# A change to a kernel

A Trainium2 kernel in raw Bass. Each change is traced through the code before it is run; then its result is given, and at the end why.

## The inputs

From the reference program:

~~~python
kernel_name = 'mk_decoder_postln_d1_seqx_r4_506d6e'
~~~

The reference program's inputs, by name, type and shape:

~~~text
x: float32 [32, 128, 256]
ctx_1024: float32 [32, 128, 256]
L0_attn_W_xproj: float32 [96, 256]
L0_attn_W_dt: float32 [256, 64]
L0_attn_b_dt: float32 [256]
L0_attn_A_log: float32 [256, 16]
L0_xattn_Wq: float32 [256, 256]
L0_xattn_Wk: float32 [256, 256]
L0_xattn_Wv: float32 [256, 256]
L0_xattn_Wo: float32 [256, 256]
L0_xattn_ln_gamma: float32 [256]
L0_xattn_ln_beta: float32 [256]
L0_ffn_Wg: float32 [256, 8]
L0_ffn_W1: float32 [8, 256, 1024]
L0_ffn_b1: float32 [8, 1024]
L0_ffn_W2: float32 [8, 1024, 256]
L0_ffn_b2: float32 [8, 256]
~~~

## The kernel

This version passes the check below. Parts that the changes do not touch are left out, as marked.

~~~python
from contextlib import ExitStack
import numpy as np
import concourse.bass as bass
from concourse import mybir
F32 = mybir.dt.float32
BF16 = mybir.dt.bfloat16
F32R = mybir.dt.float32r
I32 = mybir.dt.int32
ALU = mybir.AluOpType
ACT = mybir.ActivationFunctionType
AX = mybir.AxisListType
ds = bass.ds
P = 128
BATCH, SEQ, D = 32, 128, 256
T = BATCH * SEQ
KH = D // P
NT = T // P
NS, R = 16, 64
HEADS, DK = 16, 16
EXPERTS, FF = 8, 1024
TOPK = min(max(int(T * 2 / EXPERTS), 1), T)
EPS = 1e-5
ROW = D + EXPERTS
GB = 4
# ... lines 25 to 42 left out
    def sb(self, name, shape, dt=F32):
        return self.ctx.enter_context(self.nc.sbuf_tensor(f"{self.tag}_{name}", shape, dt))
    def ps(self, name, shape, dt=F32):
        return self.ctx.enter_context(self.nc.psum_tensor(f"{self.tag}_{name}_ps", shape, dt))
    def sem(self, name):
        return self.ctx.enter_context(self.nc.semaphore(f"{self.tag}_{name}"))
def scan_phase(nc, x1, ident, xT_dram, w_proj_dram, w_bc_dram, w_dt_dram, b_dt_dram, a_log_dram, sel_dram):
    with ExitStack() as ctx:
# ... lines 51 to 78 left out
        mean = s.sb("mean", [P, GB])
        var = s.sb("var", [P, GB])
        ln_var = s.sb("ln_var", [P, GB])
        rstd = s.sb("rstd", [P, GB])
# ... lines 83 to 113 left out
        turned = s.sem("turned")
# ... lines 115 to 118 left out
        normed = s.sem("normed")
        consts = 7
        with nc.Block() as block:
# ... lines 122 to 233 left out
            def _(act):
# ... lines 235 to 259 left out
                def decays(par, q, n):
                    act.wait_ge(scanned, q + 1)
                    for k in range(KH):
                        act.activation(decay[:, n % RING, k, :, 1:SEQ], delta[par][:, k, :, 1:SEQ], ACT.Exp,
                                       scale=a_neg[:, k, n:n + 1]).then_inc(decay_ready, 1)
# ... lines 265 to 325 left out
            def _(dve):
                def split(i, par):
# ... lines 328 to 334 left out
                    dve.tensor_tensor(bcs[par][64:96, :], bc_rest[64:96, :], bc_mid[64:96, :], ALU.subtract).then_inc(bc_step, 1)
# ... lines 336 to 338 left out
                def step_inputs(i, par):
                    g = 2 * i + par
                    dve.wait_ge(delta_ready, g + 1)
                    dve.tensor_tensor(dx[par][:], delta[par][:].rearrange("p k b t -> p k (b t)"), xT[par][:], ALU.mult).then_inc(dx_ready, 1)
                def drives(i, par, n):
# ... lines 344 to 349 left out
                    dve.tensor_tensor(drive[:, n % RING, :, :], dx[par][:],
                                      b_ps[n % 2][:].unsqueeze(1).broadcast_to([P, KH, GT]), ALU.mult).then_inc(drive_ready, 1)
                def scan(q, n):
# ... lines 353 to 355 left out
                    dve.tensor_tensor_scan(state[:, n % RING, :, :].rearrange("p k t -> p (k t)"),
                                           decay[:, n % RING, :, :, :].rearrange("p k b t -> p (k b t)"),
                                           drive[:, n % RING, :, :].rearrange("p k t -> p (k t)"),
                                           0.0, ALU.mult, ALU.add).then_inc(scanned, 1)
                def statistics(g):
                    dve.wait_ge(turned, g + 2)
# ... lines 362 to 365 left out
                def normalise(g):
# ... lines 367 to 371 left out
                    last.then_inc(normed, 1)
# ... lines 373 to 394 left out
                dve.tensor_scalar(a_neg[:], a_exp[:], -1.0, None, ALU.mult).then_inc(a_ready, 1)
# ... lines 396 to 406 left out
            def _(pool):
                def step_sizes(i, par, first=False):
# ... lines 409 to 413 left out
                    pool.tensor_tensor(delta[par][:].rearrange("p k b t -> p k (b t)"), z_log[:], z_pos[:], ALU.add).then_inc(delta_ready, 1)
                def outputs(q, n):
# ... lines 416 to 418 left out
                    pool.tensor_tensor(hc[:, n % RING, :, :], state[:, n % RING, :, :],
                                       c_sb[:, n % RING, :].unsqueeze(1).broadcast_to([P, KH, GT]), ALU.mult).then_inc(hc_ready, 1)
# ... lines 421 to 438 left out
class Seq:
    def __init__(self, pair, offset):
        self.pair, self.offset = pair, offset
        self.parity = offset % 2
        self.half = pair + offset // 2
        self.b = 2 * pair + offset
    def plus(self, n):
        return Seq(self.pair, self.offset + n)
def since(eng, sem, count):
# ... lines 448 to 454 stand in the diff
        w_kv = s.sb("w_kv", [P, KH, 2 * D])
        w_o = s.sb("w_o", [P, KH, D])
        w_g = s.sb("w_g", [P, KH, EXPERTS])
        norm = s.sb("norm", [P, 2, KH])
        even_odd = s.sb("even_odd", [P, 2])
        affine = s.sb("affine", [P, 2, 2, KH])
        pick = s.sb("pick", [P, HEADS, P], BF16)
# ... lines 462 to 464 left out
        ctxT = [s.sb(f"ctxT{i}", [P, KH, P]) for i in range(2)]
# ... lines 466 to 487 left out
        o_part = s.sb("o_part", [P, 4, 1])
        o_mean = s.sb("o_mean", [P, 1])
# ... lines 490 to 496 stand in the diff
        ident_bf = s.sb("ident_bf", [P, P], BF16)
        turn_ps = s.ps("turn", [P, 512])
# ... lines 499 to 504 left out
                 "st_ready exp_done pv_done inv_ready mix_ready mix_turned mixT_ready o_ready res_ready o_stats_ready o_moments "
                 "o_lnv_ready o_rstd_ready x2_ready x2_turned x2T_ready g_ready g_exp_ready g_den_ready gate_ready").split()
# ... lines 507 to 513 stand in the diff
            step(Seq(0, -1), "XA")
            step(Seq(0, 0), "XAB")
            step(Seq(0, 1), "XABC")
            with eng.Fori(0, LOOPED) as i:
                step(Seq(i, 2), "XABCD")
                step(Seq(i, 3), "XABCD")
            step(Seq(0, NT - 2), "ABCD")
            step(Seq(0, NT - 1), "BCD")
            step(Seq(0, NT), "CD")
            step(Seq(0, NT + 1), "D")
        with nc.Block() as block:
            @block.sync
            def _(sp):
# ... lines 527 to 530 left out
                def load_ctx(q):
                    since(sp, m["kv_ready"], q.b - 1)
                    sp.dma_start(ctxT[q.parity][:], ctxT_dram[:, :, ds(q.b * SEQ, SEQ)]).then_inc(ctx_loaded[q.parity], 16)
# ... lines 534 to 538 left out
                def store(q):
                    sp.wait_ge(m["gate_ready"], q.b + 1)
                    sp.dma_start(table_dram[ds(q.b * SEQ, SEQ), :], row[q.parity][:]).then_inc(row_stored[q.parity], 16)
                    sp.dma_start(acc_dram[ds(q.b * SEQ, SEQ), :], row[q.parity][:, 0:D]).then_inc(row_stored[q.parity], 16)
                def step(q, stages):
                    if "A" in stages:
                        load_ctx(q.plus(1))
                    if "D" in stages:
                        store(q.plus(-2))
                    if "A" in stages:
# ... lines 549 to 556 stand in the diff
                    pool.memset(v1[i][:], 1.0).then_inc(m["set_up"], 1)
                    pool.memset(qz[i][:], 0.0).then_inc(m["set_up"], 1)
                pool.memset(eps[:], EPS).then_inc(m["set_up"], 1)
                pool.memset(neg_top[:], 0.0).then_inc(m["set_up"], 1)
                pool.tensor_copy(ident_bf[:], ident[:]).then_inc(m["set_up"], 1)
                def copy_x1(q):
                    since(pool, m["x1_turned"], q.b - 1)
                    pool.tensor_copy(x1b[q.parity][:], x1[:, ds(GB + q.b, 1), :].rearrange("p o d -> p (o d)")).then_inc(m["x1b_ready"], 1)
# ... lines 565 to 577 left out
            def _(pe):
# ... lines 579 to 631 left out
                def mix_values(q, pair):
# ... lines 633 to 635 left out
                    if pair % 2 == 0:
                        pe.wait_ge(m["exp_done"], 4 * q.b + pair // 2 + 1)
# ... lines 638 to 652 left out
                def turn_x2(q):
                    pe.wait_ge(m["x2_ready"], q.b + 1)
                    pe.wait_ge(m["x1T_ready"], min(q.b + 4, NT) if isinstance(q.b, int) else q.b + 4)
# ... lines 656 to 714 left out
            def _(act):
# ... lines 716 to 724 left out
                def scale_qk(q):
                    act.wait_ge(m["qkn_turned"], q.b + 1)
                    for k in range(KH):
                        for e in range(2):
                            act.activation(qT[q.parity][:, k, e, :], turn_ps[:, k * P:(k + 1) * P], ACT.Identity,
                                           bias=affine[:, 1, e, k:k + 1], scale=affine[:, 0, e, k:k + 1])
                        c = (KH + k) * P
                        last = act.activation(kT[q.parity][:, k, :], turn_ps[:, c:c + P], ACT.Identity,
                                              bias=norm[:, 1, k:k + 1], scale=norm[:, 0, k:k + 1])
# ... lines 734 to 737 left out
                def exps(q, j):
# ... lines 739 to 741 left out
                    act.activation(prob[q.parity][:, 4 * j:4 * j + 4, :].rearrange("p h q -> p (h q)"), s_ps[j][:], ACT.Exp,
                                   scale=DK ** -0.5).then_inc(m["exp_done"], 1)
# ... lines 744 to 774 left out
            def _(dve):
# ... lines 776 to 782 left out
                def normalise_qk(q):
# ... lines 784 to 786 left out
                    dve.tensor_scalar(qkn[:, 1, :], kv_ps[:, 0:D], qk_mean[:, 1:2], qk_rstd[:, 1:2], ALU.subtract,
                                      ALU.mult).then_inc(m["qkn_ready"], 1)
# ... lines 789 to 795 left out
                def negate(q):
                    dve.wait_ge(m["top_done"], 4 * (q.b + 1))
                    dve.tensor_scalar(neg_top[:, :, 0:4], top[:].rearrange("p (j h) -> p j h", h=4), -1.0, None, ALU.mult).then_inc(m["neg_ready"], 1)
                def divide(q):
# ... lines 800 to 803 left out
                    dve.tensor_tensor(mix[:], pv[:, :, 0:DK], inv_sum[:].unsqueeze(2).broadcast_to([P, HEADS, DK]),
                                      ALU.mult).then_inc(m["mix_ready"], 1)
                def residual(q):
                    dve.wait_ge(m["o_ready"], q.b + 1)
                    dve.tensor_tensor(res[:], o_ps[:, D:2 * D], x1[:, ds(GB + q.b, 1), :].rearrange("p o d -> p (o d)"),
                                      ALU.add).then_inc(m["res_ready"], 1)
# ... lines 810 to 812 left out
                def normalise(q):
                    dve.wait_ge(m["o_rstd_ready"], q.b + 1)
                    since(dve, row_stored[q.parity], 32 * q.half)
                    dve.tensor_scalar(row[q.parity][:, 0:D], res[:], o_mean[:, 0:1], o_rstd[:, 0:1], ALU.subtract,
                                      ALU.mult).then_inc(m["x2_ready"], 1)
                def sigmoid(q):
                    dve.wait_ge(m["g_exp_ready"], q.b + 1)
                    dve.tensor_scalar(g_den[:], g_exp[:], 1.0, None, ALU.add).then_inc(m["g_den_ready"], 1)
                    dve.wait_ge(m["g_den_ready"], q.b + 1)
                    dve.reciprocal(row[q.parity][:, D:D + EXPERTS], g_den[:])
                    dve.reciprocal(gate_all[:, q.parity, :, ds(q.half, 1)].rearrange("p e o -> p (e o)"), g_den[:]).then_inc(m["gate_ready"], 1)
# ... lines 824 to 845 left out
                for i in range(2):
                    for e in range(2):
                        dve.tensor_scalar(affine[:, i, e, :], norm[:, i, :], even_odd[:, e:e + 1], None, ALU.mult).then_inc(m["affine_ready"], 1)
# ... lines 849 to 853 left out
        self.bits_i = s.sb("bits_i", list(bits_i.shape), I32)
        self.bits_f = s.sb("bits_f", list(bits_f.shape))
        self.same = s.sb("same", [P, P])
        self.before = s.sb("before", [P, P])
        self.iota = s.sb("iota", [P, 32])
        self.place = s.sb("place", [P, 1 + 2 * 16])
        self.loaded = s.sem("choice_loaded")
        self.count = 16 * len(self.drams)
# ... lines 862 to 864 left out
class Weights:
# ... lines 866 to 868 left out
        self.w1 = s.sb("w1", [P, KH * FF])
        self.w2 = s.sb("w2", [P, FF // P * D])
# ... lines 871 to 879 left out
    def piece(self, number, parity):
        first = number < self.PIECES
        stage, hi, lo, loaded, ready = ((self.w1, self.w1_hi, self.w1_lo, self.w1_loaded, self.w1_ready) if first else
                                        (self.w2, self.w2_hi, self.w2_lo, self.w2_loaded, self.w2_ready))
        c = slice(number % self.PIECES * self.PIECE, (number % self.PIECES + 1) * self.PIECE)
        return stage[:, c], hi[parity][:, c], lo[parity][:, c], loaded, ready
    def round(self, act, pair, parity, number):
        stage, hi, _, loaded, _ = self.piece(number, parity)
        act.wait_ge(loaded, 16 * (2 * pair + parity + 1))
        act.activation(hi, stage, ACT.Copy).then_inc(self.w_high, 1)
    def rest(self, engine, pair, parity, number):
# ... lines 891 to 900 stand in the diff
    with ExitStack() as ctx:
        s = Scope(nc, ctx, "choose")
        bits_i, bits_f, same, before, place = const.bits_i, const.bits_f, const.same, const.before, const.place
        same_bf = s.sb("same_bf", [P, P], BF16)
        iota_bf = s.sb("iota_bf", [P, LO], BF16)
        tile_bf = s.sb("tile_bf", [P, 2 * CH], BF16)
        gate = s.sb("gate", [P, J])
        hit = s.sb("hit", [P, 3, J])
        count = s.sb("count", [P, 3], BF16)
        reach = s.sb("reach", [P, 3])
        digit = s.sb("digit", [P, 1])
        limit = s.sb("limit", [P, 1], I32)
        base = s.sb("base", [P, 3], I32)
        trial = s.sb("trial", [P, 3], I32)
        gain = s.sb("gain", [P, 1], I32)
# ... lines 916 to 930 left out
        turned = s.sb("turned", [P, 2, M], BF16)
        hi_hot = s.sb("hi_hot", [P, M, HI], BF16)
        lo_hot = s.sb("lo_hot", [P, M, LO], BF16)
        lo_val = s.sb("lo_val", [P, M, 2, LO], BF16)
        tiles = s.sb("tiles", [P, EXPERTS, 2, LO])
        token = s.sb("token", [HI, EXPERTS, LO], I32)
        gate_ps = s.ps("gate", [P, J])
        count_ps = s.ps("count", [P, 4])
# ... lines 939 to 942 left out
        counted = s.sem("counted")
        totalled = s.sem("totalled")
        stepped = s.sem("stepped")
        chain = s.sem("chain")
# ... lines 947 to 949 left out
        starts2_ready = s.sem("starts2_ready")
        parts_turned = s.sem("parts_turned")
# ... lines 952 to 965 stand in the diff
            @block.tensor
            def _(pe):
                for par in range(2):
                    last = pe.transpose(gate_ps[:, par * P:(par + 1) * P], gate_all[:, par, :, :].rearrange("p e c -> p (e c)"), ident[:])
# ... lines 970 to 978 stand in the diff
                pe.matmul(count_ps[:, 1:2], before[:], cum[:, J - 1:J], start=True, stop=True).then_inc(starts_ready, 1)
                pe.wait_ge(stage, 8)
                pe.matmul(count_ps[:, 2:3], before[:], cum2[:, J - 1:J], start=True, stop=True).then_inc(starts2_ready, 1)
                pe.wait_ge(stage, 13)
                for h in range(2):
                    for par in range(2):
                        c = (2 * h + par) * P
                        last = pe.transpose(turn_ps[:, c:c + P], part_f[:, h, par * P:(par + 1) * P], ident[:])
# ... lines 987 to 993 stand in the diff
                            last = pe.matmul(list_ps[:, e, :], hi_hot[:, col, :], lo_val[:, col, :, :],
                                             start=(par == 0 and c == 0), stop=(par == 1 and c == CH - 1))
                last.then_inc(list_ready, 1)
            @block.gpsimd
            def _(pool):
                pool.wait_ge(const.loaded, const.count)
                pool.tensor_copy(same_bf[:], same[:]).then_inc(started, 1)
                pool.tensor_copy(iota_bf[:], const.iota[:]).then_inc(started, 1)
                pool.tensor_copy(tile_bf[:], place[:, 1:1 + 2 * CH]).then_inc(started, 1)
# ... lines 1003 to 1008 stand in the diff
                    weights.round(act, 0, 0, number)
            @block.vector
            def _(dve):
                dve.memset(limit[:], 0)
                dve.wait_ge(const.loaded, const.count)
# ... lines 1014 to 1034 stand in the diff
                dve.wait_ge(started, 5)
                dve.tensor_tensor_scan(cum[:], ones[:], equal[:], 0.0, ALU.mult, ALU.add).then_inc(stage, 1)
                dve.wait_ge(above_summed, 1)
                dve.wait_ge(starts_ready, 1)
                dve.tensor_scalar(room[:], count_ps[:, 0:1], -1.0, float(TOPK), ALU.mult, ALU.add)
                dve.tensor_copy(start[:], count_ps[:, 1:2]).then_inc(stage, 1)
                dve.wait_ge(stage, 5)
                dve.tensor_scalar(taken[:], cum[:], start[:, 0:1], room[:, 0:1], ALU.add, ALU.is_le).then_inc(stage, 1)
                dve.wait_ge(stage, 6)
                dve.tensor_tensor(equal[:], equal[:], taken[:], ALU.mult).then_inc(stage, 1)
                dve.wait_ge(stage, 7)
                dve.tensor_tensor(chosen[:], above[:], equal[:], ALU.add).then_inc(started, 1)
                dve.wait_ge(started, 6)
                dve.tensor_tensor_scan(cum2[:], ones[:], chosen[:], 0.0, ALU.mult, ALU.add).then_inc(stage, 1)
                dve.wait_ge(starts2_ready, 1)
                dve.tensor_copy(start2[:], count_ps[:, 2:3]).then_inc(stage, 1)
                dve.wait_ge(stage, 9)
                dve.scalar_tensor_tensor(slot[:], cum2[:], start2[:, 0:1], chosen[:], ALU.add, ALU.mult).then_inc(stage, 1)
                dve.wait_ge(stage, 10)
                dve.tensor_scalar(slot_i[:], slot[:], -1.0, None, ALU.add).then_inc(stage, 1)
                dve.wait_ge(stage, 11)
                dve.tensor_scalar(part_i[:, 0, :], slot_i[:], 5, None, ALU.arith_shift_right)
                dve.tensor_scalar(part_i[:, 1, :], slot_i[:], LO - 1, None, ALU.bitwise_and).then_inc(stage, 1)
                dve.wait_ge(stage, 12)
                dve.tensor_copy(part_f[:], part_i[:]).then_inc(stage, 1)
# ... lines 1060 to 1082 stand in the diff
                dve.scalar_tensor_tensor(token[:], tiles[:HI, :, 1, :], float(P), tiles[:HI, :, 0, :], ALU.mult, ALU.add).then_inc(token_ready, 1)
class Half:
    def __init__(self, pair, number):
        self.pair, self.number = pair + number // 4, number % 4
        self.parity = self.number // 2
        self.part = self.number % 2
        self.expert = 2 * self.pair + self.parity
        self.u = 4 * self.pair + self.number
    def plus(self, n):
        return Half(self.pair, self.number + n)
def expert_phase(nc, ident, weights, lists_dram, table_dram, acc_dram, w1_dram, b1_dram, w2_dram, b2_dram):
    FT = FF // P
    ST = TOPK // P
    HS = ST // 2
# ... lines 1097 to 1100 left out
    with ExitStack() as ctx:
        s = Scope(nc, ctx, "expert")
        lists = s.sb("lists", [P, EXPERTS, ST], I32)
# ... lines 1104 to 1109 left out
        gate = [s.sb(f"gate{i}", [P, ST]) for i in range(2)]
# ... lines 1111 to 1115 left out
        rows = [s.sb(f"rows{i}", [P, HS, D]) for i in range(2)]
        h_ps = [s.ps(f"h{i}", [P, W]) for i in range(2)]
        o_ps = [s.ps(f"o{i}", [P, 2 * D]) for i in range(4)]
        t_ps = [s.ps(f"t{i}", [P, W]) for i in range(2)]
# ... lines 1120 to 1126 stand in the diff
        turned = s.sem("turned")
        x_high = s.sem("x_high")
# ... lines 1129 to 1150 left out
        with nc.Block() as block:
            @block.sync
            def _(sp):
                sp.dma_start(lists[:], lists_dram.rearrange("e (p s) -> p e s", s=ST)).then_inc(lists_loaded, 16)
                def load(pair, par, first=False):
                    e = 2 * pair + par
                    if not (first and par == 0):
                        sp.wait_ge(w1_ready, PIECES * e)
                        sp.dma_start(weights.w1[:], w1_dram[ds(e, 1)].rearrange("o p a b -> (o p) (a b)")).then_inc(weights.w1_loaded, 16)
                        sp.wait_ge(w2_ready, PIECES * e)
                        sp.dma_start(weights.w2[:], w2_dram[ds(e, 1)].rearrange("o p a b -> (o p) (a b)")).then_inc(weights.w2_loaded, 16)
                    if not first:
                        sp.wait_ge(gelu_done, 2 * FT * (e - 1))
                    sp.dma_start(b1[par][:], b1_dram[ds(e, 1)].rearrange("o p a -> (o p) a")).then_inc(b1_loaded[par], 16)
                    if not first:
                        sp.wait_ge(rows_ready, ST * (e - 1))
                    sp.dma_start(b2[par][:], b2_dram[ds(e, 1)].broadcast_to([P, D])).then_inc(b2_loaded[par], 16)
# ... lines 1168 to 1173 left out
            def _(pool):
                def gather(pair, par, first=False):
                    e = 2 * pair + par
                    if not first:
                        for part in range(2):
                            pool.wait_ge(scattered[part], 16 * HS * (e - 1))
                        pool.wait_ge(turned, 4 * (e - 1))
                        pool.wait_ge(gate_ready, e - 1)
                    pool.tensor_copy(lst[par][:], lists[:, ds(e, 1), :].rearrange("p o s -> p (o s)")).then_inc(lst_ready, 1)
                    pool.wait_ge(lst_ready, e + 1)
                    pool.sem_inc(waited, 1)
# ... lines 1185 to 1191 stand in the diff
                        if t == 0 and h.part == 0:
                            for part in range(2):
                                since(pool, scattered[part], 16 * HS * h.expert)
                        pool.sem_inc(waited, 1)
                        n = HS * h.part + t
                        pool.indirect_dma_start(out=acc_dram, out_offset=bass.IndirectOffsetOnAxis(ap=lst[h.parity][:, n:n + 1], axis=0),
                                                in_=rows[h.part][:, t, :], in_offset=None, compute_op=ALU.add
                                                ).then_inc(scattered[h.part], 16)
# ... lines 1200 to 1213 left out
                for part in range(2):
                    pool.wait_ge(scattered[part], 16 * HS * EXPERTS)
            @block.tensor
            def _(pe):
                def products(out, pairs, start, stop):
                    for n, (a_hi, a_lo, b_hi, b_lo) in enumerate(pairs):
                        begin, end = start and n == 0, stop and n == len(pairs) - 1
                        pe.matmul(out, a_hi, b_hi, start=begin, stop=False, skip_group_check=True)
                        pe.matmul(out, a_hi, b_lo, start=False, stop=False, skip_group_check=True)
# ... lines 1223 to 1229 stand in the diff
                    last.then_inc(turned, 1)
                def first(h, f):
# ... lines 1232 to 1234 left out
                    since(pe, gelu_done, FT * h.u + f - 1)
                    pairs = []
                    for k in range(KH):
                        c = slice(k * FF + f * P, k * FF + (f + 1) * P)
# ... lines 1239 to 1270 left out
            def _(act):
                nc.scalar.preload_act_table_set("gelu_and_others")
                def gelu(h, f):
                    if f == 0:
                        act.wait_ge(b1_loaded[h.parity], 16 * (h.pair + 1))
                    since(act, hid_ready, FT * h.u + f - 1)
                    act.wait_ge(h_ready, FT * h.u + f + 1)
                    act.activation(hid[:, f % 2, :], h_ps[f % 2][:], ACT.Gelu, bias=b1[h.parity][:, f:f + 1]).then_inc(gelu_done, 1)
# ... lines 1279 to 1282 left out
                def half(h, before=True, after=True):
                    for f in range(FT):
                        gelu(h, f)
                        if has_next_expert(h):
                            n = h.plus(2)
                            weights.round(act, n.pair, n.parity, FT * h.part + f)
# ... lines 1289 to 1291 left out
            def _(dve):
                def rest_of_hidden(h, f):
                    dve.wait_ge(hid_high, FT * h.u + f + 1)
# ... lines 1295 to 1301 stand in the diff
                    dve.tensor_copy(x_hi[h.part][:, k, :], t_ps[k][:]).then_inc(x_high, 1)
                    dve.wait_ge(x_high, KH * h.u + k + 1)
                    dve.tensor_tensor(x_lo[h.part][:, k, :], t_ps[k][:], x_hi[h.part][:, k, :].bitcast(F32), ALU.subtract).then_inc(x_ready, 1)
                def weigh(h):
                    dve.wait_ge(hid_used, FT * (h.u + 1))
                    since(dve, scattered[h.part], 16 * HS * h.expert)
                    dve.wait_ge(b2_loaded[h.parity], 16 * (h.pair + 1))
                    for b in range(2):
                        dve.tensor_tensor(rows[h.part][:, 2 * b:2 * b + 2, :], o_ps[2 * h.part + b][:].rearrange("p (t d) -> p t d", d=D),
                                          b2[h.parity][:].unsqueeze(1).broadcast_to([P, 2, D]), ALU.add).then_inc(biased, 1)
                    dve.wait_ge(gate_ready, h.expert + 1)
                    for t in range(HS):
# ... lines 1314 to 1316 left out
                        dve.tensor_scalar(rows[h.part][:, t, :], rows[h.part][:, t, :], gate[h.parity][:, n:n + 1], None,
                                          ALU.mult).then_inc(rows_ready, 1)
                def half(h, before=True, after=True):
                    for f in range(FT):
                        rest_of_hidden(h, f)
                        if has_next_expert(h):
                            n = h.plus(2)
                            weights.rest(dve, n.pair, n.parity, FT * h.part + f)
                        if before and f == LAG:
                            weigh(h.plus(-1))
                        if after and f == 4:
                            if h.part == 1:
                                take_gates(h.plus(1))
# ... lines 1330 to 1338 stand in the diff
    C = 8
    CHUNKS = T // (P * C)
    with ExitStack() as ctx:
        s = Scope(nc, ctx, "final")
        a = [s.sb(f"a{i}", [P, C, D]) for i in range(2)]
        o = [s.sb(f"o{i}", [P, C, D]) for i in range(2)]
        stats = s.sb("stats", [P, C, 6])
        part = s.sb("part", [P, 4, C])
        mean = s.sb("mean", [P, C])
# ... lines 1348 to 1354 stand in the diff
        moments = s.sem("moments")
        lnv_ready = s.sem("lnv_ready")
        rstd_ready = s.sem("rstd_ready")
        normed = s.sem("normed")
        set_up = s.sem("set_up")
        def both(eng, step):
            step(0, 0)
            step(0, 1)
            with eng.Fori(1, CHUNKS // 2) as i:
                step(i, 0)
                step(i, 1)
        with nc.Block() as block:
            @block.sync
            def _(sp):
                def load(i, par):
                    c = 2 * i + par
                    since(sp, normed, c - 1)
                    sp.dma_start(a[par][:], acc_dram[ds(c * P * C, P * C), :].rearrange("(p t) d -> p t d", t=C)).then_inc(loaded[par], 16)
                both(sp, load)
            @block.scalar
            def _(act):
                def step(i, par):
                    c = 2 * i + par
# ... lines 1378 to 1385 stand in the diff
                act.wait_ge(set_up, 1)
                both(act, step)
                for q in stored:
                    act.wait_ge(q, 16 * (CHUNKS // 2))
            @block.vector
            def _(dve):
                def step(i, par):
                    c = 2 * i + par
                    dve.wait_ge(loaded[par], 16 * (i + 1))
                    for t in range(C):
                        last = dve.bn_stats(stats[:, t, :], a[par][:, t, :])
# ... lines 1397 to 1406 stand in the diff
          bits_i, bits_f, same, before, iota, place, w1, b1, w2, b2, out):
    table = nc.dram_tensor("table", (T, ROW), F32, kind="Internal").ap()
    acc = nc.dram_tensor("acc", (T, D), F32, kind="Internal").ap()
    lists = nc.dram_tensor("lists", (EXPERTS, TOPK), I32, kind="Internal").ap()
    with ExitStack() as ctx:
# ... lines 1412 to 1425 stand in the diff
           L0_xattn_Wv, L0_xattn_Wo, L0_xattn_ln_gamma, L0_xattn_ln_beta, L0_ffn_Wg, L0_ffn_W1, L0_ffn_b1,
           L0_ffn_W2, L0_ffn_b2):
# ... lines 1428 to 1436 left out
    for part in range(3):
# ... lines 1438 to 1442 left out
    place = np.zeros((P, 1 + NT), np.float32)
    place[:, 0] = np.arange(P)
    for parity in range(2):
        place[:, 1 + parity * 16:1 + (parity + 1) * 16] = 2 * np.arange(16) + parity
    head_of = np.arange(P) // DK % 2
    even_odd = np.stack([head_of == 0, head_of == 1], axis=1).astype(np.float32)
    pick = np.zeros((P, HEADS, P), ml_dtypes.bfloat16)
# ... lines 1450 to 1452 left out
    arrays = {
# ... lines 1454 to 1469 left out
        "bits_i": np.tile(bits, (P, 1, 1)),
        "bits_f": np.tile(bits[:-1, 0].astype(np.float32), (P, 1)),
# ... lines 1472 to 1486 left out
~~~

## The check

Each version is built for the chip and then run in the instruction-level simulator with its race detector on. The run must end, and the outputs must be finite and agree with the reference within bounds. A version can fail by a data race, a semaphore race, a deadlock, NaN or inf, wrong values, a read of memory that it has not written, or a refusal by the build. The simulator fills memory that was never written with NaN and refuses most reads of bytes that still belong to an earlier tile.

## Change 1, to the kernel above

~~~diff
--- before.py
+++ after.py
@@ -448,7 +448,7 @@
     if not (isinstance(count, int) and count < 1):
         eng.wait_ge(sem, count)
 def attention_phase(nc, x1, ident, gate_all, ctxT_dram, w_q_dram, w_kv_dram, w_o_dram, w_g_dram, norm_dram,
-                    even_odd_dram, pick_dram, table_dram, acc_dram, choice):
+                    even_odd_dram, pick_dram, table_dram, acc_dram, choice, row, row_stored):
     with ExitStack() as ctx:
         s = Scope(nc, ctx, "attn")
         w_q = s.sb("w_q", [P, KH, D])
@@ -490,7 +490,6 @@
         o_var = s.sb("o_var", [P, 1])
         o_lnv = s.sb("o_lnv", [P, 1])
         o_rstd = s.sb("o_rstd", [P, 1])
-        row = [s.sb(f"row{i}", [P, ROW]) for i in range(2)]
         x2T = s.sb("x2T", [P, KH, P])
         g_exp = s.sb("g_exp", [P, EXPERTS])
         g_den = s.sb("g_den", [P, EXPERTS])
@@ -507,7 +506,6 @@
         m = {n: s.sem(n) for n in names}
         ctx_loaded = [s.sem(f"ctx_loaded{i}") for i in range(2)]
         qz_moved = [s.sem(f"qz_moved{i}") for i in range(2)]
-        row_stored = [s.sem(f"row_stored{i}") for i in range(2)]
         consts = 7
         LOOPED = (NT - 4) // 2
         def passes(eng, step):
@@ -549,8 +547,6 @@
                         spread_queries(q.plus(1))
                 sp.wait_ge(m["set_up"], 7)
                 passes(sp, step)
-                for r in row_stored:
-                    sp.wait_ge(r, 32 * (NT // 2))
             @block.gpsimd
             def _(pool):
                 for i in range(2):
@@ -891,10 +887,11 @@
         stage, hi, lo, _, ready = self.piece(number, parity)
         engine.wait_ge(self.w_high, 2 * self.PIECES * (2 * pair + parity) + number + 1)
         engine.tensor_tensor(lo, stage, hi.bitcast(F32), ALU.subtract).then_inc(ready, 1)
-def choose_phase(nc, ident, gate_all, lists_dram, const, weights, w1_dram, w2_dram):
+def choose_phase(nc, ident, gate_all, row_stored, lists_dram, const, weights, w1_dram, w2_dram):
     CH = P // EXPERTS
     J = T // CH
     ROUNDS = 15
+    UNROLL = 3
     LO = 32
     HI = TOPK // LO
     M = 2 * P
@@ -952,14 +949,27 @@
         turned_ready = s.sem("turned_ready")
         hi_ready = s.sem("hi_ready")
         lo_ready = s.sem("lo_ready")
+        place_ready = s.sem("place_ready")
+        tile_ready = s.sem("tile_ready")
+        last_tile_ready = s.sem("last_tile_ready")
         list_ready = s.sem("list_ready")
         token_ready = s.sem("token_ready")
         list_stored = s.sem("list_stored")
+        BLOCK = 2 * CH
+        BLOCKS = EXPERTS // 2
+        def times_tile(engine, b, par, ready):
+            c = slice(par * P + b * BLOCK, par * P + (b + 1) * BLOCK)
+            engine.tensor_tensor(lo_val[:, c, 1, :].rearrange("p (e c) l -> p e c l", e=2),
+                                 lo_hot[:, c, :].rearrange("p (e c) l -> p e c l", e=2),
+                                 tile_bf[:, par * CH:(par + 1) * CH].unsqueeze(1).unsqueeze(3).broadcast_to([P, 2, CH, LO]),
+                                 ALU.mult).then_inc(ready, 1)
         with nc.Block() as block:
             @block.sync
             def _(sp):
                 sp.dma_start(weights.w1[:], w1_dram[0].rearrange("p a b -> p (a b)")).then_inc(weights.w1_loaded, 16)
                 sp.dma_start(weights.w2[:], w2_dram[0].rearrange("p a b -> p (a b)")).then_inc(weights.w2_loaded, 16)
+                for r in row_stored:
+                    sp.wait_ge(r, 32 * (NT // 2))
                 sp.wait_ge(token_ready, 1)
                 sp.dma_start(lists_dram.rearrange("e (h l) -> h e l", l=LO), token[:]).then_inc(list_stored, 16)
                 sp.wait_ge(list_stored, 16)
@@ -970,9 +980,10 @@
                 last.then_inc(gate_turned, 1)
                 pe.wait_ge(const.loaded, const.count)
                 pe.wait_ge(started, 4)
-                with pe.Fori(0, ROUNDS) as i:
-                    pe.wait_ge(counted, i + 1)
-                    pe.matmul(count_ps[:, 0:3], same_bf[:], count[:], start=True, stop=True).then_inc(totalled, 1)
+                with pe.Fori(0, ROUNDS // UNROLL) as i:
+                    for n in range(UNROLL):
+                        pe.wait_ge(counted, UNROLL * i + n + 1)
+                        pe.matmul(count_ps[:, 0:3], same_bf[:], count[:], start=True, stop=True).then_inc(totalled, 1)
                 pe.wait_ge(stage, 3)
                 pe.matmul(count_ps[:, 0:1], same[:], n_above[:], start=True, stop=True).then_inc(above_summed, 1)
                 pe.wait_ge(stage, 4)
@@ -987,7 +998,10 @@
                 last.then_inc(parts_turned, 1)
                 for e in range(EXPERTS):
                     pe.wait_ge(hi_ready, e // 2 + 1)
-                    pe.wait_ge(lo_ready, 4 * (e // 2 + 1))
+                    pe.wait_ge(place_ready, e // 2 + 1)
+                    pe.wait_ge(tile_ready, min(2 * (e // 2 + 1), EXPERTS - 1))
+                    if e == EXPERTS - 2:
+                        pe.wait_ge(last_tile_ready, 1)
                     for par in range(2):
                         for c in range(CH):
                             col = par * P + e * CH + c
@@ -1003,6 +1017,11 @@
                 pool.memset(ones[:], 1.0).then_inc(started, 1)
                 for number in range(2 * weights.PIECES):
                     weights.rest(pool, 0, 0, number)
+                for b in range(BLOCKS):
+                    pool.wait_ge(lo_ready, b + 1)
+                    times_tile(pool, b, 0, tile_ready)
+                    if b < BLOCKS - 1:
+                        times_tile(pool, b, 1, tile_ready)
             @block.scalar
             def _(act):
                 for number in range(2 * weights.PIECES):
@@ -1014,21 +1033,23 @@
                 dve.tensor_copy(trial[:], bits_i[:, 0, :])
                 dve.wait_ge(gate_turned, 1)
                 dve.tensor_copy(gate[:], gate_ps[:]).then_inc(stepped, 1)
-                with dve.Fori(0, ROUNDS) as i:
-                    dve.wait_ge(stepped, 2 * i + 1)
-                    for j in range(3):
-                        last = dve.tensor_scalar(hit[:, j, :], gate[:], trial[:, j:j + 1].bitcast(F32), None, ALU.is_ge, ALU.add,
-                                                 accum_out=count[:, j:j + 1])
-                    last.then_inc(counted, 1)
-                    dve.tensor_tensor(base[:], limit[:].broadcast_to([P, 3]), bits_i[:, ds(i + 1, 1), :].rearrange("p o b -> p (o b)"),
-                                      ALU.bitwise_or).then_inc(chain, 1)
-                    dve.wait_ge(totalled, i + 1)
-                    dve.tensor_scalar(reach[:], count_ps[:, 0:3], float(TOPK), None, ALU.is_ge, ALU.add, accum_out=digit[:]).then_inc(chain, 1)
-                    dve.wait_ge(chain, 3 * i + 2)
-                    dve.tensor_scalar(gain[:], digit[:], bits_f[:, ds(i, 1)], None, ALU.mult).then_inc(chain, 1)
-                    dve.wait_ge(chain, 3 * i + 3)
-                    dve.tensor_tensor(trial[:], base[:], gain[:].broadcast_to([P, 3]), ALU.bitwise_or).then_inc(stepped, 1)
-                    dve.tensor_tensor(limit[:], limit[:], gain[:], ALU.bitwise_or).then_inc(stepped, 1)
+                with dve.Fori(0, ROUNDS // UNROLL) as i:
+                    for n in range(UNROLL):
+                        q = UNROLL * i + n
+                        dve.wait_ge(stepped, 2 * q + 1)
+                        for j in range(3):
+                            last = dve.tensor_scalar(hit[:, j, :], gate[:], trial[:, j:j + 1].bitcast(F32), None, ALU.is_ge, ALU.add,
+                                                     accum_out=count[:, j:j + 1])
+                        last.then_inc(counted, 1)
+                        dve.tensor_tensor(base[:], limit[:].broadcast_to([P, 3]), bits_i[:, ds(q + 1, 1), :].rearrange("p o b -> p (o b)"),
+                                          ALU.bitwise_or).then_inc(chain, 1)
+                        dve.wait_ge(totalled, q + 1)
+                        dve.tensor_scalar(reach[:], count_ps[:, 0:3], float(TOPK), None, ALU.is_ge, ALU.add, accum_out=digit[:]).then_inc(chain, 1)
+                        dve.wait_ge(chain, 3 * q + 2)
+                        dve.tensor_scalar(gain[:], digit[:], bits_f[:, ds(q, 1)], None, ALU.mult).then_inc(chain, 1)
+                        dve.wait_ge(chain, 3 * q + 3)
+                        dve.tensor_tensor(trial[:], base[:], gain[:].broadcast_to([P, 3]), ALU.bitwise_or).then_inc(stepped, 1)
+                        dve.tensor_tensor(limit[:], limit[:], gain[:], ALU.bitwise_or).then_inc(stepped, 1)
                 dve.wait_ge(stepped, 2 * ROUNDS + 1)
                 dve.tensor_scalar(above[:], gate[:], trial[:, 0:1].bitcast(F32), None, ALU.is_gt, ALU.add, accum_out=n_above[:]).then_inc(stage, 3)
                 dve.tensor_scalar(equal[:], gate[:], trial[:, 0:1].bitcast(F32), None, ALU.is_equal).then_inc(started, 1)
@@ -1060,23 +1081,17 @@
                 dve.wait_ge(parts_turned, 1)
                 dve.tensor_copy(turned[:].rearrange("p h m -> p (h m)"), turn_ps[:]).then_inc(turned_ready, 1)
                 dve.wait_ge(turned_ready, 1)
-                by_parity = lambda t: t.rearrange("p (r m) -> p r m", r=2)
-                BLOCK = 2 * CH
-                for b in range(EXPERTS // 2):
+                for b in range(BLOCKS):
                     cols = slice(b * BLOCK, (b + 1) * BLOCK)
                     for hot, n, ready in ((lo_hot, 1, lo_ready), (hi_hot, 0, hi_ready)):
                         dve.tensor_tensor(hot[:].rearrange("p (r m) l -> p r m l", r=2)[:, :, cols, :],
-                                          by_parity(turned[:, n, :])[:, :, cols].unsqueeze(3).broadcast_to([P, 2, BLOCK, LO]),
+                                          turned[:, n, :].rearrange("p (r m) -> p r m", r=2)[:, :, cols].unsqueeze(3).broadcast_to([P, 2, BLOCK, LO]),
                                           iota_bf[:].unsqueeze(1).unsqueeze(1).broadcast_to([P, 2, BLOCK, LO]), ALU.is_equal).then_inc(ready, 1)
-                    dve.wait_ge(lo_ready, 4 * b + 1)
+                    dve.wait_ge(lo_ready, b + 1)
                     dve.tensor_scalar(lo_val[:].rearrange("p (r m) a l -> p r m a l", r=2)[:, :, cols, 0, :],
-                                      lo_hot[:].rearrange("p (r m) l -> p r m l", r=2)[:, :, cols, :], place[:, 0:1], None, ALU.mult).then_inc(lo_ready, 1)
-                    for par in range(2):
-                        c = slice(par * P + b * BLOCK, par * P + (b + 1) * BLOCK)
-                        dve.tensor_tensor(lo_val[:, c, 1, :].rearrange("p (e c) l -> p e c l", e=2),
-                                          lo_hot[:, c, :].rearrange("p (e c) l -> p e c l", e=2),
-                                          tile_bf[:, par * CH:(par + 1) * CH].unsqueeze(1).unsqueeze(3).broadcast_to([P, 2, CH, LO]),
-                                          ALU.mult).then_inc(lo_ready, 1)
+                                      lo_hot[:].rearrange("p (r m) l -> p r m l", r=2)[:, :, cols, :], place[:, 0:1], None, ALU.mult).then_inc(place_ready, 1)
+                    if b == BLOCKS - 1:
+                        times_tile(dve, b, 1, last_tile_ready)
                 dve.wait_ge(list_ready, 1)
                 dve.tensor_copy(tiles[:HI].rearrange("p e a l -> p e (a l)"), list_ps[:]).then_inc(stepped, 1)
                 dve.wait_ge(stepped, 2 * ROUNDS + 2)
@@ -1120,7 +1135,7 @@
         lists_loaded = s.sem("lists_loaded")
         b1_loaded = [s.sem(f"b1_loaded{i}") for i in range(2)]
         b2_loaded = [s.sem(f"b2_loaded{i}") for i in range(2)]
-        gathered = [s.sem(f"gathered{i}") for i in range(2)]
+        gathered = [[s.sem(f"gathered{i}{part}") for part in range(2)] for i in range(2)]
         scattered = [s.sem(f"scattered{i}") for i in range(2)]
         lst_ready = s.sem("lst_ready")
         gate_ready = s.sem("gate_ready")
@@ -1185,7 +1200,7 @@
                     for t in range(ST):
                         pool.indirect_dma_start(out=xg[par][:, t, :], out_offset=None, in_=table_dram,
                                                 in_offset=bass.IndirectOffsetOnAxis(ap=lst[par][:, t:t + 1], axis=0)
-                                                ).then_inc(gathered[par], 16)
+                                                ).then_inc(gathered[par][t // HS], 16)
                 def scatter(h):
                     for t in range(HS):
                         pool.wait_ge(rows_ready, HS * h.u + t + 1)
@@ -1223,7 +1238,7 @@
                         last = pe.matmul(out, a_lo, b_hi, start=False, stop=end, skip_group_check=True)
                     return last
                 def turn(h, k):
-                    pe.wait_ge(gathered[h.parity], 16 * ST * (h.pair + 1))
+                    pe.wait_ge(gathered[h.parity][h.part], 16 * HS * (h.pair + 1))
                     since(pe, x_ready, KH * h.u + k - 1)
                     for t in range(HS):
                         last = pe.transpose(t_ps[k][:, t * P:(t + 1) * P], xg[h.parity][:, HS * h.part + t, k * P:(k + 1) * P], ident[:])
@@ -1295,7 +1310,8 @@
                     dve.tensor_tensor(hid_lo[:, f % RING_H, :], hid[:, f % 2, :], hid_hi[:, f % RING_H, :].bitcast(F32),
                                       ALU.subtract).then_inc(hid_ready, 1)
                 def take_gates(h):
-                    dve.wait_ge(gathered[h.parity], 16 * ST * (h.pair + 1))
+                    for part in range(2):
+                        dve.wait_ge(gathered[h.parity][part], 16 * HS * (h.pair + 1))
                     dve.tensor_copy(gate[h.parity][:], xg[h.parity][:, :, ds(D + h.expert, 1)].rearrange("p s o -> p (s o)")).then_inc(gate_ready, 1)
                 def split_rows(h, k):
                     dve.wait_ge(turned, KH * h.u + k + 1)
@@ -1330,9 +1346,9 @@
                             split_rows(h.plus(1), 0)
                         if after and f == 6:
                             split_rows(h.plus(1), 1)
-                take_gates(Half(0, 0))
                 split_rows(Half(0, 0), 0)
                 split_rows(Half(0, 0), 1)
+                take_gates(Half(0, 0))
                 halves(dve, half)
                 weigh(Half(PAIRS - 1, 3))
 def final_phase(nc, acc_dram, out_dram):
@@ -1348,7 +1364,9 @@
         var = s.sb("var", [P, C])
         lnv = s.sb("lnv", [P, C])
         rstd = s.sb("rstd", [P, C])
+        shift = s.sb("shift", [P, C])
         eps = s.sb("eps", [P, 1])
+        shift_ready = s.sem("shift_ready")
         loaded = [s.sem(f"loaded{i}") for i in range(2)]
         stored = [s.sem(f"stored{i}") for i in range(2)]
         stats_ready = s.sem("stats_ready")
@@ -1378,8 +1396,12 @@
                     act.wait_ge(moments, 3 * (c + 1))
                     act.activation(lnv[:], var[:], ACT.Ln, bias=eps[:, 0:1]).then_inc(lnv_ready, 1)
                     act.wait_ge(lnv_ready, c + 1)
-                    since(act, normed, c)
                     act.activation(rstd[:], lnv[:], ACT.Exp, scale=-0.5).then_inc(rstd_ready, 1)
+                    act.wait_ge(shift_ready, c + 1)
+                    since(act, stored[par], 16 * i)
+                    for t in range(C):
+                        last = act.activation(o[par][:, t, :], a[par][:, t, :], ACT.Identity, bias=shift[:, t:t + 1], scale=rstd[:, t:t + 1])
+                    last.then_inc(normed, 1)
                     act.wait_ge(normed, c + 1)
                     act.dma_start(out_dram[ds(c * P * C, P * C), :].rearrange("(p t) d -> p t d", t=C), o[par][:]).then_inc(stored[par], 16)
                 nc.scalar.preload_act_table_set("natural_log_exp_and_others")
@@ -1397,10 +1419,8 @@
                     last.then_inc(stats_ready, 1)
                     merge_moments(dve, stats, stats_ready, c + 1, part, mean, var, moments, c)
                     dve.wait_ge(rstd_ready, c + 1)
-                    since(dve, stored[par], 16 * i)
-                    for t in range(C):
-                        last = dve.tensor_scalar(o[par][:, t, :], a[par][:, t, :], mean[:, t:t + 1], rstd[:, t:t + 1], ALU.subtract, ALU.mult)
-                    last.then_inc(normed, 1)
+                    since(dve, normed, c)
+                    dve.scalar_tensor_tensor(shift[:], mean[:], -1.0, rstd[:], ALU.mult, ALU.mult).then_inc(shift_ready, 1)
                 dve.memset(eps[:], EPS).then_inc(set_up, 1)
                 both(dve, step)
 def build(nc, xT, w_proj, w_bc, w_dt, b_dt, a_log, sel, ident_dram, ctxT, w_q, w_kv, w_o, w_g, norm, even_odd, pick,
@@ -1412,14 +1432,16 @@
         s = Scope(nc, ctx, "all")
         ident = s.sb("ident", [P, P])
         gate_all = s.sb("gate_all", [P, 2, EXPERTS, NT // 2])
+        row = [s.sb(f"row{i}", [P, ROW]) for i in range(2)]
+        row_stored = [s.sem(f"row_stored{i}") for i in range(2)]
         choice = ChoiceConstants(s, bits_i, bits_f, same, before, iota, place)
         with ExitStack() as front:
             x1 = Scope(nc, front, "front").sb("x1", [P, GB + NT, D])
             scan_phase(nc, x1, (ident, ident_dram), xT, w_proj, w_bc, w_dt, b_dt, a_log, sel)
-            attention_phase(nc, x1, ident, gate_all, ctxT, w_q, w_kv, w_o, w_g, norm, even_odd, pick, table, acc, choice)
+            attention_phase(nc, x1, ident, gate_all, ctxT, w_q, w_kv, w_o, w_g, norm, even_odd, pick, table, acc, choice, row, row_stored)
         with ExitStack() as back:
             weights = Weights(Scope(nc, back, "weights"))
-            choose_phase(nc, ident, gate_all, lists, choice, weights, w1, w2)
+            choose_phase(nc, ident, gate_all, row_stored, lists, choice, weights, w1, w2)
             expert_phase(nc, ident, weights, lists, table, acc, w1, b1, w2, b2)
         final_phase(nc, acc, out)
 def kernel(x, ctx_1024, L0_attn_W_xproj, L0_attn_W_dt, L0_attn_b_dt, L0_attn_A_log, L0_xattn_Wq, L0_xattn_Wk,
~~~

### Trace

1. The hunks in the diff's order.
 - Attention: `row` and `row_stored` become arguments. Their local creation and SP's final wait for 512 are removed.
 - Choose: `UNROLL = 3`, semaphores `place_ready`, `tile_ready`, `last_tile_ready`, and helper `times_tile`. SP waits on `row_stored`, and the PE and DVE rounds are unrolled.
 - Choose lists: PE waits are split. Pool takes seven of the eight tile products and DVE the last.
 - Expert: `gathered` becomes four semaphores indexed [parity][part], and the first `take_gates` moves after two `split_rows`.
 - Final: new `shift` and `shift_ready`. The normalisation moves from DVE to ACT as Identity with scale and bias.
 - Build: `row` and `row_stored` live in the outer scope.

2. `row` and `row_stored`. Can the last stores still be reading `row` when its bytes are reused? `row` now belongs to scope "all", so the `front` stack does not free it, and the weights cannot land on it. `store(q)` issues two DMAs of 16, so each parity ends at 32·16 = 512. SP in choose waits for 32·(NT//2) = 512 on both before it stores the lists. The first read of `table_dram` is the gather in the expert block, after `list_stored` and after the choose block ends. The two weight loads issued before that wait write the weight buffers only. In-loop reuse stays guarded by `since(dve, row_stored[q.parity], 32 * q.half)`. Growth outside attention is 2·264·4 = 2112 bytes per partition, and the scan total cannot be formed from the printed lines.

3. Unrolled rounds. 15 // 3 = 5 trips cover q = 0..14.
 - Trip i=0: PE waits `counted` 1, 2, 3; DVE waits `stepped` 1, 3, 5 and `totalled` 1, 2, 3.
 - Trip i=2: q = 6, 7, 8; `stepped` 13, 15, 17; `chain` at q=7 waits 23 and 24.
 - Trip i=4: q = 12, 13, 14; `stepped` 25, 27, 29; `totalled` 15.
 
 Each round adds 3 to `chain` (base, reach, gain) and 2 to `stepped`, which starts at 1. After 15 rounds `stepped` is 31, matching `2 * ROUNDS + 1`. `bits_i` is read at q+1, at most 15, the same top index as before. Is `count` overwritten while PE reads it? The next hit writes come after `totalled` q+1 and the `stepped` wait, so no.

4. The tile products. Pool adds to `tile_ready` for b = 0, 1, 2 twice and for b = 3 once, seven in all. PE waits min(2(e//2+1), 7): 2, 2, 4, 4, 6, 6, 7, 7. At e = 6 it also waits `last_tile_ready` 1, which holds for e = 7 by PE's program order. For e = 2 it needs b = 1 with both parities, the third and fourth increments, which is exactly 4. `place_ready` has one increment per block and is waited at e//2+1. All three planes PE reads, `hi_hot` and both slots of `lo_val`, are covered.

5. Could Pool read `lo_hot` or `tile_bf` too early? `lo_hot` for block b is behind `lo_ready` b+1, and only the single DVE equality of that block now increments it. `tile_bf` is Pool's own early copy, and the Trainium skill warns that consecutive Pool instructions are no barrier between the Q7 cores. The consumer reads the same partitions on the same core. More strongly, DVE waits `started` 5 before any `lo_ready` increment, and that 5 is Pool's four plus DVE's `equal`. Completion of `tile_bf` therefore reaches Pool through `lo_ready`. DVE's own b = 3 product lies behind the same wait.

6. Do the two engines write overlapping bytes of `lo_val`? DVE's tensor_scalar writes slot 0 and the products write slot 1. At b = 3 Pool writes columns 96..127 and DVE 224..255, so the ranges are disjoint. Shapes are [128, 2, 16, 32] on all three operands. All operands are bf16 in SBUF, which GpSimd can reach. Shared port locking costs time only.

7. Does Pool's place in its stream stall anything? The products follow 2·PIECES calls of `weights.rest`. These need ACT's rounds, which need the weight loads, issued by SP before any wait. No leg waits on PE's list matmuls, so no cycle forms.

8. Gather semaphores. ST = 8 and HS = 4. t = 0..3 add to part 0 and t = 4..7 to part 1, 64 each per expert. `turn` for half part p reads slots 4p..4p+3 and waits 64·(pair+1) on that same part. `take_gates` reads all eight slots and waits on both parts. The skill says partial DMA counts do not tell which bytes landed, and that two transfers sharing a semaphore can fill each other's count. Here every wait is for the full sum of what was issued. The next pair's issue is held by `turned` 4(e−1) and `gate_ready` e−1, after which all earlier waits on that parity have passed. At e = 2 that is `turned` 4 and `gate_ready` 1, both for expert 0.

9. The moved `take_gates(Half(0, 0))`. The first `split_rows` need `turned` 1 and 2, which need only part 0 of gather 0. `gate` is first read in `weigh` after `gate_ready` 1. If gather 2 waits for `gate_ready` 1, DVE reaches it without needing gather 2.

10. Final phase, chunk c. DVE does stats and moments, ACT does Ln then Exp, DVE waits `rstd_ready` c+1 and writes `shift`, and ACT waits `shift_ready` c+1 and normalises. Is there a circular wait? DVE's `since(dve, normed, c)` needs ACT's chunk c−1, which needs `shift_ready` c from DVE's previous step. At c = 0 the integer count skips it; c = 1 needs 1; c = 7 in the loop needs 7. It progresses.

11. Was the removed `since(act, normed, c)` needed? It protected `rstd` from overwrite. Its readers for chunk c−1 are now DVE's `shift`, finished before ACT passed `shift_ready` c, and ACT's activations, finished before ACT passed `normed` c ahead of its DMA. Both precede the next Exp. ACT's own read after write of `rstd` goes through `rstd_ready`, DVE and `shift_ready`, so it waits for completion rather than for queue order.

12. Other buffers there. `a[par]` is reloaded only after `normed` c−1, after chunk c−2's last ACT read, itself later than that chunk's stats. `o[par]` is rewritten after `stored[par]` 16·i. `shift` is rewritten after `normed` c. `var` is rewritten after DVE passed `rstd_ready`, hence after Ln. `mean` is read by DVE behind the complete moments chain.

13. Arithmetic. The operand order matches the `slot` call: (mean·−1)·rstd. The skill gives ACTIVATE as func(scale·in + bias), so the result is rstd·a − mean·rstd, which equals the old expression. [P,1] columns serve as bias and scale, as in `scale_qk`.

14. Weighing. No printed line leaves an access unordered or a count unreachable. The riskiest new access is Pool's read of `lo_hot` and `tile_bf` in `times_tile`, closed by `pool.wait_ge(lo_ready, b + 1)`. What stays open is the scan phase's space with 2112 more bytes. The forecast is a pass.

Verdict before the run: it passes the check (chance of passing: 86 in 100).

### Result

The version passed the check.

## Why change 1 passed

A near version failed with a semaphore race:

~~~text
SemaphoreRace: DVE (I-4817) increments semaphore 203:choose_tile_ready from 6 to 7 and is not ordered after PE (I-4295)'s wait for it >= 2, which can be met by Pool (I-4612) (incremented it to 1), Pool (I-4613) (incremented it to 2) and also by Pool (I-4612) (incremented it to 1) and this update: on hardware the wait may pass after either.
~~~

From that version to this one:

~~~diff
--- before.py
+++ after.py
@@ -952,4 +952,5 @@
         place_ready = s.sem("place_ready")
         tile_ready = s.sem("tile_ready")
+        last_tile_ready = s.sem("last_tile_ready")
         list_ready = s.sem("list_ready")
         token_ready = s.sem("token_ready")
@@ -957,10 +958,10 @@
         BLOCK = 2 * CH
         BLOCKS = EXPERTS // 2
-        def times_tile(engine, b, par):
+        def times_tile(engine, b, par, ready):
             c = slice(par * P + b * BLOCK, par * P + (b + 1) * BLOCK)
             engine.tensor_tensor(lo_val[:, c, 1, :].rearrange("p (e c) l -> p e c l", e=2),
                                  lo_hot[:, c, :].rearrange("p (e c) l -> p e c l", e=2),
                                  tile_bf[:, par * CH:(par + 1) * CH].unsqueeze(1).unsqueeze(3).broadcast_to([P, 2, CH, LO]),
-                                 ALU.mult).then_inc(tile_ready, 1)
+                                 ALU.mult).then_inc(ready, 1)
         with nc.Block() as block:
             @block.sync
@@ -999,5 +1000,7 @@
                     pe.wait_ge(hi_ready, e // 2 + 1)
                     pe.wait_ge(place_ready, e // 2 + 1)
-                    pe.wait_ge(tile_ready, 2 * (e // 2 + 1))
+                    pe.wait_ge(tile_ready, min(2 * (e // 2 + 1), EXPERTS - 1))
+                    if e == EXPERTS - 2:
+                        pe.wait_ge(last_tile_ready, 1)
                     for par in range(2):
                         for c in range(CH):
@@ -1017,7 +1020,7 @@
                 for b in range(BLOCKS):
                     pool.wait_ge(lo_ready, b + 1)
-                    times_tile(pool, b, 0)
+                    times_tile(pool, b, 0, tile_ready)
                     if b < BLOCKS - 1:
-                        times_tile(pool, b, 1)
+                        times_tile(pool, b, 1, tile_ready)
             @block.scalar
             def _(act):
@@ -1089,5 +1092,5 @@
                                       lo_hot[:].rearrange("p (r m) l -> p r m l", r=2)[:, :, cols, :], place[:, 0:1], None, ALU.mult).then_inc(place_ready, 1)
                     if b == BLOCKS - 1:
-                        times_tile(dve, b, 1)
+                        times_tile(dve, b, 1, last_tile_ready)
                 dve.wait_ge(list_ready, 1)
                 dve.tensor_copy(tiles[:HI].rearrange("p e a l -> p e (a l)"), list_ps[:]).then_inc(stepped, 1)
~~~

The likeliest break was the count that PE waits on for the tile products. Seven of the eight run on Pool and one on DVE, and PE's matmuls must see the right ones finished.

In the near version DVE's product incremented the same `tile_ready` as Pool's. The message states the rule: PE's wait for >= 2 could be met by Pool's two increments, or by Pool's first plus DVE's. DVE's increment was ordered neither after that wait nor after Pool's two increments that the wait counts. In the second case the matmuls for e = 0 could start before Pool's second product of block 0 had written `lo_val`.

In this version `tile_ready` is incremented by Pool alone: two each for b = 0, 1, 2 and one for b = 3, seven in all. `min(2 * (e // 2 + 1), EXPERTS - 1)` gives 2, 2, 4, 4, 6, 6, 7, 7, each met by one engine's increments. DVE's product signals `last_tile_ready`, which PE waits for at `if e == EXPERTS - 2:`; e = 7 follows on the same queue.

The kernel before the change had DVE alone increment `lo_ready`, so its waits on 4 per block had one incrementing engine.

On a chip. No chip run of this version is shown, and a pass in the simulator leaves that open.

The trace in hindsight. Step 4 decided it: seven Pool increments, waits capped at 7, and a separate semaphore for DVE's product. It counted them correctly but did not say why one shared semaphore would fail.

Step 10 is false in "c = 7 in the loop needs 7": `CHUNKS = T // (P * C)` is 4096 // 1024 = 4, so c ends at 3, where the wait is for 3. The order that the step argues holds for c = 0 to 3.

Steps 10 and 12 lean partly on left-out lines: the body of `merge_moments`. The pass settles the space doubt of step 14.

To carry over. When work counted by one semaphore is divided between two engines, check for each wait whether the other engine's unordered increment could stand in for the one meant; a separate semaphore per engine, with the thresholds recounted, closes it.
